# A change to a kernel

A Trainium2 kernel in raw Bass. Each change is traced through the code before it is run; then its result is given, and at the end why.

## The inputs

The reference program's inputs, by name, type and shape:

~~~text
x: float32 [16, 100, 256]
ctx_768: float32 [16, 361, 192]
mask_BxS2_bf1: bool [16, 361]
L0_attn_Wqkv: float32 [768, 256]
L0_attn_bqkv: float32 [768]
L0_attn_Wr: float32 [257, 16]
L0_attn_br: float32 [257]
L0_xattn_W_Q: float32 [256, 256]
L0_xattn_W_K: float32 [192, 256]
L0_xattn_W_V: float32 [192, 256]
L0_xattn_W_O: float32 [256, 256]
L0_xattn_ln_lat_g: float32 [256]
L0_xattn_ln_lat_b: float32 [256]
L0_xattn_ln_in_g: float32 [192]
L0_xattn_ln_in_b: float32 [192]
L0_ffn_U1: float32 [256, 64]
L0_ffn_V1: float32 [64, 1024]
L0_ffn_b1: float32 [1024]
L0_ffn_U2: float32 [1024, 64]
L0_ffn_V2: float32 [64, 256]
L0_ffn_b2: float32 [256]
L1_attn_qkv_w: float32 [768, 256]
L1_attn_qkv_b: float32 [768]
L1_attn_out_w: float32 [256, 256]
L1_attn_out_b: float32 [256]
L1_xattn_Wq: float32 [256, 256]
L1_xattn_Wk: float32 [192, 256]
L1_xattn_Wv: float32 [192, 256]
L1_xattn_Wo: float32 [256, 256]
L1_ffn_router_w: float32 [8, 256]
L1_ffn_router_b: float32 [8]
L1_ffn_w_up: float32 [8, 512, 256]
L1_ffn_w_down: float32 [8, 256, 512]
L1_ffn_shared_w_up: float32 [1, 512, 256]
L1_ffn_shared_w_down: float32 [1, 256, 512]
~~~

## The kernel

This version passes the check below. Parts that the changes do not touch are left out, as marked.

~~~python
from contextlib import ExitStack
import concourse.bass as bass
from concourse import mybir
from concourse.alu_op_type import AluOpType as ALU
ACT = mybir.ActivationFunctionType
AX = mybir.AxisListType.X
F32, BF16, U8 = mybir.dt.float32, mybir.dt.bfloat16, mybir.dt.uint8
F32R = mybir.dt.float32r
B, T, D = 16, 100, 256
S, DC = 361, 192
G = 4
GT = G * T
C = D // 128
CK = DC // 2
JT = [(0, 128), (128, 128), (256, S - 256)]
FF, RANK = 1024, 64
E, F = 8, 512
# ... lines 18 to 22 left out
BIG = 3.3895313892515355e38
EPS = 1e-5
PIECES = [0, 0, 1, 0, 2, 1]
WPIECES = [0, 1, 0, 2, 0, 1]
NSTACK = 16 * len(PIECES)
WSLOTS = 3
# ... lines 29 to 42 stand in the diff
        if name == phase:
            assert i < uses, (ring, phase, i)
            return before + i + 1
        before += uses
    raise KeyError(phase)
S0_STEPS = {(h, s): [(n, 0)] for h in range(4) for s, n in enumerate(("content", "rows"))}
# ... lines 49 to 77 left out
class Self:
    heads, scale, hgs, keys, tiles, lead = 16, 0.25, 4, T, [(0, T)], 2
    def __init__(self, phase, relative, steps, last, then):
        self.p, self.relative, self.steps, self.last, self.then = phase, relative, steps, last, then
class Cross:
    keys, tiles, relative, last = S, JT, False, {}
    def __init__(self, phase, pre, heads, scale, masked, lead, steps):
        self.p, self.pre, self.heads, self.scale, self.masked = phase, pre, heads, scale, masked
        self.hgs, self.lead, self.steps = heads // 4, lead, steps
CROSS1 = Cross("C1", "P1", 8, float(32 ** -0.5), False, 1, C1_STEPS)
CROSS4 = Cross("C4", "P4", 16, 0.25, True, 3, C4_STEPS)
SELF0, SELF3 = Self("S0", True, S0_STEPS, S0_LAST, CROSS1), Self("S3", False, S3_STEPS, S3_LAST, CROSS4)
def beside(L, b, hg, slot):
    found = []
    for name, i in L.steps.get((hg, slot), []):
        if name in ("turn", "keys", "split", "values", "keysb", "mask", "qbd"):
            found += [(name, i, L, b + 1)] if b + 1 < G else []
        elif name in ("stats", "cz", "q"):
            found += [(name, i, L, b + 2)] if b + 2 < G else []
        elif name in ("out", "norm"):
            found += [(name, i, L, b - 1)] if b > 0 else []
        else:
            ahead = 3 if name == "content" else L.lead
            bb, hh = divmod(b * L.hgs + hg + ahead, L.hgs)
            if bb < G:
                found += [(name, 4 * hh + i if name == "head" else hh, L, bb)]
# ... lines 104 to 109 stand in the diff
            return ctx.enter_context(nc.sbuf_tensor(name, shape, dt))
        def sb_both(name, shape):
            with nc.sbuf_tensor(name, shape, F32) as plain:
                pass
            return plain, sb(name + "_r", shape, F32R)
        def sem(name):
            return ctx.enter_context(nc.semaphore(name))
        wqkv = {0: sb("wqkv0", [128, C, 3 * D]), 3: sb("wqkv3", [128, C, 3 * D])}
        bqk = {0: sb("bqk0", [128, 4]), 3: sb("bqk3", [128, 4])}
        bv = {0: sb("bv0", [T, D]), 3: sb("bv3", [T, D])}
# ... lines 120 to 129 left out
        rw, rb = sb("rw", [128, C, E]), sb("rb", [T, E])
# ... lines 131 to 156 left out
        rec = sb("rec", [T, 16])
        o = sb("o", [T, D])
        onT = sb("onT", [128, C, T])
# ... lines 160 to 166 left out
        def region(start, parts, shape, dt):
            size, n = (2 if dt == BF16 else 4), 1
            for s in shape:
                n *= s
            assert start % 4 == 0 and start + n * size <= UNION
            v = (union_r if dt == F32R else union)[0:parts, start // 4:(start + n * size) // 4]
            if dt == BF16:
                v = v.bitcast(dt)
            if len(shape) > 1:
                names = "abcd"[:len(shape)]
                v = v.rearrange(f"p ({' '.join(names)}) -> p {' '.join(names)}",
                                **{k: s for k, s in zip(names, shape)})
            return v
# ... lines 180 to 192 left out
        rowbias = region(26736, T, [2, S], F32)
        colbias = region(29624, 128, [2, 4], F32)
        hid = region(29696, 128, [8, GT], F32)
        ptok = region(0, 128, [GT], F32)
        qtok = region(1600, 128, [GT], F32)
        comb = region(0, T, [12, G, E], F32)
        ctop = region(1536, 128, [GT], F32)
        yT = region(3200, 128, [C, GT], F32)
        wh_slots = [region(6400, 128, [2, 1024], F32R), region(14592, 128, [2, 1024], F32R),
                    qbd_r[:].rearrange("p s n -> p (s n)")[:, 0:2048].rearrange("p (a n) -> p a n", a=2)]
# ... lines 203 to 209 stand in the diff
        k0_dram = nc.dram_tensor("k0_pieces", (3, D, GT), BF16).ap()
        kp_dram = nc.dram_tensor("k_pieces", (2, 3, D, S), BF16).ap()
        qp_dram = nc.dram_tensor("q_pieces", (3, D, GT), BF16).ap()
        banks = {r: [ctx.enter_context(nc.psum_tensor(f"{r}_{i}", [128, 512], F32)) for i in range(n)]
                 for r, n in DEPTH.items()}
        def bank(ring, n):
            return banks[ring][(n - 1) % DEPTH[ring]]
# ... lines 217 to 221 left out
        def gsem(name):
            s = sem(name)
            group_sems.append(s)
            return s
        full = {r: gsem(f"{r}_full") for r in DEPTH}
        done = {r: gsem(f"{r}_done") for r in DEPTH}
# ... lines 228 to 259 left out
        dve_step, pool_step = gsem("dve_step"), gsem("pool_step")
# ... lines 261 to 289 left out
        def q_operands(L, b, c, dst):
            per = L.heads // C
            m = mask16 if per == 8 else mask32
            return (dst[:, b % 2, c * per * T:(c + 1) * per * T].rearrange("p (h t) -> p h t", h=per),
                    qT[:, c, b * T:(b + 1) * T].unsqueeze(1).broadcast_to([128, per, T]), m[:].unsqueeze(2).broadcast_to([128, per, T]))
        def half(k):
            return experts[:, k // 2 % WSLOTS, k % 2 * 1024:(k % 2 + 1) * 1024]
        def wait_half_used(engine, k):
            e = k // 2
            if k % 2:
                engine.wait_ge(down_used, e + 1)
            else:
                engine.wait_ge(full["pb"], nth("pb", "M5", e * FC + FC - 1))
# ... lines 303 to 312 stand in the diff
                sync.dma_start(z[:], a["x"][0:G].rearrange("b t d -> t b d")).then_inc(x_in, 16)
                sync.dma_start(ident[:], a["ident"]).then_inc(w_const, 16)
                sync.dma_start(wqkv[0][:], a["wqkv0"]).then_inc(w_self0, 16)
                sync.dma_start(bqk[0][:], a["bqk0"]).then_inc(w_self0, 16)
                sync.dma_start(bv[0][:], a["bv0"].partition_broadcast(T)).then_inc(w_self0, 16)
# ... lines 318 to 322 left out
            def _(act):
# ... lines 324 to 338 left out
                act.dma_start(colmask[0:S - 256, 2, :], a["maskT"][256:S, :]).then_inc(w_cross4, 16)
# ... lines 340 to 342 left out
                act.dma_start(rb[:], a["rb"].partition_broadcast(T)).then_inc(w_router, 16)
            @block.vector
            def _(dve):
                nc.vector.memset(negones[:], -1.0).then_inc(made, 1)
                nc.vector.memset(rec[:], 1.0).then_inc(y_out, 1)
# ... lines 348 to 371 left out
                nc.vector.tensor_scalar(r, hb, pick[:, 0:1], None, ALU.mult).then_inc(made, 1)
                dve.wait_ge(made, 12)
                nc.vector.scalar_tensor_tensor(out=r2, in0=mb, scalar=pick[:, 1:2], in1=r, op0=ALU.mult, op1=ALU.add).then_inc(made, 1)
                dve.wait_ge(made, 13)
                nc.vector.scalar_tensor_tensor(out=wstack[:], in0=lb, scalar=pick[:, 2:3], in1=r2, op0=ALU.mult, op1=ALU.add).then_inc(made, 1)
                dve.wait_ge(made, 14)
        with nc.Fori(0, B // G, 1) as g:
            with nc.Block() as block:
                @block.sync
                def _(sync):
                    def load_cT(b):
                        src = a["ctxT"][bass.ds(g * G + b, 1)].rearrange("a d s -> (a d) s")
                        sync.dma_start(cT[:, b % 2, :, :], src.rearrange("(k p) s -> p k s", p=CK)).then_inc(cT_in[b % 2], 16)
# ... lines 385 to 394 left out
                    for b in range(G):
                        if b < 2:
                            sync.wait_ge(full["pa"], nth("pa", "S0", 6))
                        else:
                            sync.wait_ge(full["pk1"], kv_fill(CROSS1, b - 2, "pk1", 0))
                            sync.wait_ge(full["pk0"], kv_fill(CROSS1, b - 2, "pk0", 0))
                        src = a["ctx"][bass.ds(g * G + b, 1)].rearrange("a s d -> (a s) d")
                        sync.dma_start(cx[:, b % 2, 0:2, :], src[0:256, :].rearrange("(j p) d -> p j d", p=128)).then_inc(cx_in[b % 2], 16)
                        sync.dma_start(cx[0:S - 256, b % 2, 2, :], src[256:S, :]).then_inc(cx_in[b % 2], 16)
                    sync.wait_ge(full["pk0"], nth("pk0", "X1", 0))
# ... lines 405 to 411 stand in the diff
                        sync.dma_start(kp_dram[b % 2, 0].rearrange("(c p) k -> p c k", p=128), kxTb[:, b % 2, :, 0:S]).then_inc(k_out, 16)
                        for i in range(2):
                            sync.dma_start(kp_dram[b % 2, 1 + i].rearrange("(c p) k -> p c k", p=128), k_low[:, i]).then_inc(k_out, 16)
                        sync.wait_ge(k_out, 48 * (b + 1))
                        if b > 1:
                            sync.wait_ge(full["pb"], pb_exp(CROSS4, b - 2, 3, 2))
                        for s, piece in enumerate(WPIECES):
                            sync.dma_start(k4stack[16 * s:16 * s + 16, b % 2, :, 0:S], kp_dram[b % 2, piece].rearrange("(h d) k -> d h k", d=16)).then_inc(k4_in[b % 2], 16)
                        if b == 0:
# ... lines 421 to 424 left out
                            for part, (t0, t1) in enumerate(((0, T), (T, GT))):
                                for s, piece in enumerate(PIECES):
                                    sync.dma_start(q4stack[16 * s:16 * s + 16, :, t0:t1], qp_dram[piece].rearrange("(h d) t -> d h t", d=16)[:, :, t0:t1]).then_inc(q4_in[part], 16)
                        if b < 2:
                            sync.wait_ge(full["pk1"], kv_fill(CROSS4, b, "pk1", 2))
                            load_cT(b + 2)
                    sync.wait_ge(full["pb"], pb_exp(CROSS4, G - 1, 3, 2))
# ... lines 432 to 436 left out
                    for b in range(G):
                        sync.wait_ge(ln_done, LN["M5"] + b + 1)
                        sync.dma_start(out[bass.ds(g * G + b, 1)].rearrange("a t d -> (a t) d"), x[:, b, :]).then_inc(y_out, 16)
                @block.tensor
                def _(pe):
                    mm = nc.tensor.matmul
                    def claim(ring, n):
                        if n > DEPTH[ring]:
                            pe.wait_ge(done[ring], n - DEPTH[ring])
                        return bank(ring, n)
# ... lines 447 to 483 left out
                    def turn(L, b):
# ... lines 485 to 492 left out
                    def wait_context(L, b):
                        if L is CROSS1:
                            pe.wait_ge(done["pk0"], kv_fill(L, b, "pk0", 0))
                            pe.wait_ge(done["pk1"], kv_fill(L, b, "pk1", 0))
# ... lines 497 to 508 left out
                    def values(L, b, i):
# ... lines 510 to 550 left out
                    def exp_scores(L, b, hg, j):
# ... lines 552 to 558 left out
                        elif L is CROSS4:
# ... lines 560 to 570 left out
                            last.then_inc(full["pb"], 1)
# ... lines 572 to 580 left out
                        mm(p, negones[:, 0:J], dshift[:, d % 4, :], start=False, stop=True).then_inc(full["pb"], 1)
                    def times_v(L, b, hg):
                        d = hg_of(L, b, hg)
                        slot, p = d % 3, bank("po", 1)
                        if hg == 0:
                            n = nth("po", L.p, b)
                            if n > 1:
                                pe.wait_ge(done["po"], n - 1)
# ... lines 589 to 595 stand in the diff
                            for u in range(4):
                                h = 4 * hg + u
                                if isinstance(L, Self):
                                    v = v16[:, b, h, :]
                                else:
                                    v = vx[0:J, b % 2, j, 32 * h:32 * h + 32]
                                last = mm(p[32 * u:32 * u + 32, hg * T:(hg + 1) * T], v, pT[0:J, slot, j, u * T:(u + 1) * T],
                                          start=(j == 0), stop=(j == last_tile), skip_group_check=True)
                        if L is CROSS1:
                            for j, (j0, J) in enumerate(L.tiles):
                                for u in range(4):
                                    last = mm(p[32 * u:32 * u + 32, (2 + hg) * T:(3 + hg) * T], ones32[0:J, :], pT[0:J, slot, j, u * T:(u + 1) * T],
# ... lines 608 to 635 stand in the diff
                                turn(M, bb)
                            elif name == "keys":
                                keys(M, bb, i)
                            elif name == "values":
                                values(M, bb, i)
                            elif name == "content":
                                content(bb, i)
                            elif name == "rows":
                                rows(M, bb, i)
                            elif name == "head":
# ... lines 646 to 677 left out
                    wait_xT("X0")
# ... lines 679 to 683 left out
                    wait_xT("X1")
# ... lines 685 to 689 left out
                    wait_xT("X2")
                    project_T("pk0", nth("pk0", "F2", 0), u1, 0)
                    pe.wait_ge(done["pk0"], nth("pk0", "F2", 0))
                    NF = FF // 128
                    n_po = nth("po", "F2", 0)
                    for i in range(NF + LAG):
                        if i < NF:
                            n = nth("pb", "F2", i)
                            mm(claim("pb", n)[:, 0:GT], v1[:, i * 128:(i + 1) * 128], ptok, start=True, stop=True).then_inc(full["pb"], 1)
                        if i >= LAG:
# ... lines 700 to 702 left out
                            pe.wait_ge(done["pb"], nth("pb", "F2", f))
                            last = mm(bank("po", 1)[:, 0:GT], u2[:, f, :], hid[:, f, :], start=(f == 0), stop=(f == NF - 1))
                    last.then_inc(full["po"], 1)
                    pe.wait_ge(done["po"], n_po)
                    for b in range(G):
                        p = claim("pa", nth("pa", "F2", b))
                        mm(p[0:T, 0:D], qtok[:, b * T:(b + 1) * T], v2[:], start=True, stop=True).then_inc(full["pa"], 1)
                    pe.wait_ge(w_self3, 96)
                    transpose_x("X3", x, ln_done, [LN["F2"] + b + 1 for b in range(G)], range(G))
                    wait_xT("X3")
                    self_project(3, SELF3)
                    attention(SELF3, 3, "X4", x, ln_done, [LN["S3"] + b + 1 for b in range(G)])
                    transpose_x("X4", x, ln_done, [LN["S3"] + b + 1 for b in range(G)], [3])
                    wait_xT("X4")
                    for i in range(C):
                        project_T(*q_fill(CROSS4, i), wq[4], 128 * i)
                    attention(CROSS4, 4, "X5", x, ln_done, [LN["C4"] + b + 1 for b in range(G)])
# ... lines 720 to 733 stand in the diff
                            e, f = divmod(i, FC)
                            if f == 0:
                                pe.wait_ge(half_lo, 2 * e + 1)
                            p = claim("pb", nth("pb", "M5", i))
                            steps = [(w.rearrange("p (c f) -> p c f", c=C)[:, c, f * 128:(f + 1) * 128], x_parts[:, x, c, :])
# ... lines 739 to 741 left out
                            last.then_inc(full["pb"], 1)
# ... lines 743 to 757 left out
                        if i == FC:
                            pe.wait_ge(comb_made, 1)
                            p = claim("pk0", nth("pk0", "M5", 0))
                            for b in range(G):
                                last = nc.tensor.transpose(p[0:E, b * T:(b + 1) * T], comb[:, 11, b, :], ident[0:T, 0:T])
                            last.then_inc(full["pk0"], 1)
                            pe.wait_ge(done["pk0"], nth("pk0", "M5", 0))
                        if i % FC == 0 and 0 < i < chunks:
                            e = i // FC - 1
                            if e > 0:
                                pe.wait_ge(gated, FC * e)
                            else:
# ... lines 770 to 778 stand in the diff
                @block.scalar
                def _(act):
                    fn = nc.scalar.activation
                    def copy_xT(ph):
                        n = nth("pk0", ph, 0)
                        act.wait_ge(full["pk0"], n)
                        fn(xT[:, 0, :], bank("pk0", n)[:, 0:GT], ACT.Copy).then_inc(done["pk0"], 1)
                    def project_q(L):
                        for c in range(C):
                            ring, n = q_fill(L, c)
                            act.wait_ge(full[ring], n)
                            if L is CROSS4:
                                fn(pieces[:, 0, c, :], bank(ring, n)[:, 0:GT], ACT.Copy).then_inc(q_high, 1)
                            fn(qT[:, c, :], bank(ring, n)[:, 0:GT], ACT.Copy).then_inc(done[ring], 1)
# ... lines 793 to 795 left out
                    def self_project(li, L):
                        for i in range(4):
                            n = nth("pk0", L.p, i)
                            act.wait_ge(full["pk0"], n)
                            dst = (qT if i < C else kT)[:, i % C, :]
                            fn(dst, bank("pk0", n)[:, 0:GT], ACT.Identity, bias=bqk[li][:, i:i + 1]).then_inc(done["pk0"], 1)
                    def steps_beside(L, b, hg, slot):
                        for name, i, M, bb in beside(L, b, hg, slot):
                            if name == "turn":
                                n = kv_fill(M, bb, "pk0", 0)
                                act.wait_ge(full["pk0"], n)
                                fn(cT[:, bb % 2, 0, :], bank("pk0", n)[0:CK, 0:S], ACT.Identity, bias=in_gb[:, 2:3], scale=in_gb[:, 0:1]).then_inc(done["pk0"], 1)
                            elif name == "keys" and M is CROSS4:
# ... lines 809 to 812 left out
                                fn(kxTb[:, bb % 2, i, 0:S], bank("pk0", n)[:, 0:S], ACT.Copy).then_inc(k_high, 1)
                            elif name == "values":
                                J = JT[i][1]
                                n = kv_fill(M, bb, "pk1", (1 if M is CROSS1 else 0) + i)
                                act.wait_ge(full["pk1"], n)
                                src = bank("pk1", n)[0:J, 0:D]
                                if M is CROSS1:
                                    fn(vx[0:J, bb % 2, i, 0:D], src, ACT.Copy).then_inc(done["pk1"], 1)
# ... lines 821 to 824 left out
                            elif name == "split":
                                act.wait_ge(done["pk0"], kv_fill(M, bb, "pk0", i))
                                fn(k_low[:, 0, i, :], k_rest[:, i, :], ACT.Copy).then_inc(k_mid, 1)
                            elif name == "keys":
                                n = kv_fill(M, bb, "pk0", (1 if M is CROSS1 else 0) + i)
                                act.wait_ge(full["pk0"], n)
                                fn(kxT[:, bb % 2, i, :], bank("pk0", n)[:, 0:S], ACT.Copy).then_inc(done["pk0"], 1)
                    def attention(L):
                        for u in range(G * L.hgs):
# ... lines 834 to 837 left out
                            for j, (j0, J) in enumerate(L.tiles):
                                n = pb_exp(L, b, hg, j)
                                act.wait_ge(full["pb"], n)
                                src, dst = bank("pb", n)[0:J, 0:4 * T], pT[0:J, d % 3, j, :]
                                scale = 1.0 if L.relative else L.scale
                                if L is CROSS4:
                                    if hg == 0 and j == 0:
                                        act.wait_ge(bias_made, 3 * b + 3)
                                    fn(dst, src, ACT.Exp, bias=colbias[0:J, b % 2, j:j + 1], scale=scale).then_inc(done["pb"], 1)
                                else:
                                    fn(dst, src, ACT.Exp, scale=scale).then_inc(done["pb"], 1)
# ... lines 849 to 853 left out
                    def heads_out(L, b):
                        act.wait_ge(pv_done, hg_of(L, b, L.hgs - 1) + 1)
                        fn(oT[:].rearrange("p h t -> p (h t)"), bank("po", 1)[:, 0:4 * T], ACT.Copy).then_inc(done["po"], 1)
# ... lines 857 to 864 left out
                    for k in range(1, 13, 2):
                        n = nth("pb", "S0", k // 2)
                        act.wait_ge(full["pb"], n)
                        fn(pos[:, :, 8 * k:8 * k + 8], bank("pb", n)[0:T, :].rearrange("p (i m) -> p m i", i=8), ACT.Copy).then_inc(done["pb"], 1)
# ... lines 869 to 872 left out
                    fn(xT[:, 0, :], bank("pk0", n)[:, 0:GT], ACT.Identity, bias=lat_gb[:, 2:3], scale=lat_gb[:, 0:1]).then_inc(done["pk0"], 1)
# ... lines 874 to 879 left out
                    fn(ptok, bank("pk0", n)[:, 0:GT], ACT.Copy).then_inc(done["pk0"], 1)
                    for i in range(FF // 128):
                        n = nth("pb", "F2", i)
                        act.wait_ge(full["pb"], n)
                        fn(hid[:, i, :], bank("pb", n)[:, 0:GT], ACT.Gelu_apprx_tanh, bias=b1c[:, i:i + 1]).then_inc(done["pb"], 1)
                    act.wait_ge(full["po"], 1)
                    fn(qtok, bank("po", 1)[:, 0:GT], ACT.Identity, bias=one64[:]).then_inc(done["po"], 1)
# ... lines 887 to 895 left out
                    act.wait_ge(done["pk1"], nth("pk1", "X5", 0))
                    act.wait_ge(done["pk0"], nth("pk0", "X5", 0))
# ... lines 898 to 903 left out
                    for i in range(NE * FC + 1):
                        if i < NE * FC:
                            if i == FC + 1:
                                n = nth("pk0", "M5", 0)
                                act.wait_ge(full["pk0"], n)
                                fn(ctop[0:E, :], bank("pk0", n)[0:E, 0:GT], ACT.Copy).then_inc(done["pk0"], 1)
                            n = nth("pb", "M5", i)
                            act.wait_ge(full["pb"], n)
                            fn(hid[:, i % 4, :], bank("pb", n)[:, 0:GT], ACT.Silu).then_inc(done["pb"], 1)
                        if i > 0:
                            if i - 1 < FC:
                                act.wait_ge(done["pb"], nth("pb", "M5", i - 1))
# ... lines 916 to 923 left out
                def _(pool):
# ... lines 925 to 929 left out
                    def q_bf16(L, b):
                        if b > 1:
                            pool.wait_ge(full["pa"], pa_max(L, b - 2, L.heads - 1))
                        else:
                            pool.wait_ge(qbdb_made, QBDB[L.p] + 2)
                        for c in range(C):
                            nc.gpsimd.tensor_tensor(*q_operands(L, b, c, qbdb), ALU.mult).then_inc(qbdb_made, 1)
                    def diagonal_shifts(L, b, hg):
                        d = hg_of(L, b, hg)
                        if d >= 4:
                            for_L, bb, hh = owner(d - 4)
                            pool.wait_ge(full["pb"], pb_exp(for_L, bb, hh, len(for_L.tiles) - 1))
                        pool.wait_ge(done["pa"], pa_max(L, b, 4 * hg + 3 if isinstance(L, Cross) else hg))
                        dst = dshift[:, d % 4, :].rearrange("p (h t) -> p h t", h=4)
                        i3 = ident[0:T, 0:T].unsqueeze(1).broadcast_to([T, 4, T])
                        m = shift[:, b % 2, 4 * hg:4 * hg + 4].unsqueeze(2).broadcast_to([T, 4, T])
                        nc.gpsimd.tensor_tensor(dst, i3, m, ALU.mult).then_inc(dshift_made, 1)
# ... lines 947 to 951 left out
                    def inverse_std(what, b):
# ... lines 953 to 955 left out
                        nc.gpsimd.tensor_scalar(vare[0:P, r % 4, 0:n], mv[0:P, r % 4, 0:n, 1], EPS, None, ALU.add).then_inc(pool_step, 1)
# ... lines 957 to 959 left out
                    def attention(L):
# ... lines 961 to 970 left out
                        for u in range(G * L.hgs):
# ... lines 972 to 988 left out
                            if L is CROSS1 and hg == 0 and b + 1 < G:
                                if b > 0:
                                    pool.wait_ge(full["pb"], pb_exp(L, b - 1, L.hgs - 1, len(L.tiles) - 1))
# ... lines 992 to 1002 left out
                    pool.wait_ge(pv_done, hg_of(CROSS1, G - 1, 1) + 1)
# ... lines 1004 to 1014 left out
                def _(dve):
# ... lines 1016 to 1021 left out
                    def copy_xT(ph):
                        n = nth("pk1", ph, 0)
                        dve.wait_ge(full["pk1"], n)
                        v.tensor_copy(xT[:, 1, :], bank("pk1", n)[:, 0:GT]).then_inc(done["pk1"], 1)
                    def moments(src, what, b):
                        r = ASK[(what, b)]
                        then(v.bn_stats(bn6[0:T, r % 4, :], src))
                        v.bn_aggr(mv[0:T, r % 4, 0, :], bn6[0:T, r % 4, :]).then_inc(var_made, 1)
                    def normalised(dst, src, what, b, signal):
                        r = ASK[(what, b)]
                        dve.wait_ge(rstd_made, r + 1)
                        v.tensor_scalar(dst, src, mv[0:T, r % 4, 0, 0:1], rstd[0:T, r % 4, 0:1], ALU.subtract, ALU.mult).then_inc(signal, 1)
                    def split(src, last_copy, dst, made):
                        dve.wait_ge(done["pk0"], last_copy)
                        then(v.tensor_copy(dst[:, 0], src[:]))
                        then(v.tensor_tensor(rest[:], src[:], dst[:, 0], ALU.subtract))
# ... lines 1038 to 1044 stand in the diff
                        else:
                            ins.then_inc(done[ring], 1)
                            dve.wait_ge(done[ring], ring_n)
                    def sums_and_norms(ph, first):
                        for b in range(G + 1):
                            if b < G:
                                n = nth("pa", ph, first + b)
                                if b > 1:
                                    dve.wait_ge(ln_done, LN[ph] + b - 1)
                                dve.wait_ge(full["pa"], n)
                                add_x(bank("pa", n)[0:T, 0:D], b, n, "pa")
                                moments(y[:, b % 2, :], ph, b)
                            if b > 0:
                                normalised(x[:, b - 1, :], y[:, (b - 1) % 2, :], ph, b - 1, ln_done)
                    def self_values(li, L):
                        for b in range(G):
                            n = nth("pk1", L.p, b)
                            dve.wait_ge(full["pk1"], n)
                            v.tensor_tensor(v16[:, b, :, 0:16], bank("pk1", n)[0:T, 0:D].rearrange("p (h d) -> p h d", h=16),
                                            bv[li][:].rearrange("p (h d) -> p h d", h=16), ALU.add).then_inc(done["pk1"], 1)
# ... lines 1065 to 1079 left out
                    def turned(L, b):
                        n = kv_fill(L, b, "pk1", 0)
                        dve.wait_ge(full["pk1"], n)
                        v.tensor_scalar(cT[:, b % 2, 1, :], bank("pk1", n)[0:CK, 0:S], in_gb[:, 1:2], in_gb[:, 3:4], ALU.mult, ALU.add).then_inc(done["pk1"], 1)
                    def keys_bf16(L, b):
                        dve.wait_ge(done["pk0"], kv_fill(L, b, "pk0", USES["pk0"][L.pre] - 1))
                        v.tensor_copy(kxTb[:, b % 2, :, 0:S], kxT[:, b % 2, :, :]).then_inc(kTb_made, 1)
                    def mask_bias(b, batch):
                        row = rowmask[:, bass.ds(batch * S, S)]
                        v.tensor_scalar(rowbias[:, b % 2, :], row, 1.0, BIG, ALU.subtract, ALU.mult).then_inc(bias_made, 1)
                        for P, j0, j1 in ((128, 0, 2), (S - 256, 2, 3)):
                            col = colmask[0:P, j0:j1, bass.ds(batch, 1)].rearrange("p j a -> p (j a)")
                            v.tensor_scalar(colbias[0:P, b % 2, j0:j1], col, 1.0, BIG * CROSS4.scale, ALU.subtract, ALU.mult).then_inc(bias_made, 1)
                    def q_bf16(L, b, chunks=range(C)):
                        for c in chunks:
# ... lines 1095 to 1097 left out
                            v.tensor_tensor(*q_operands(L, b, c, qbdb), ALU.mult).then_inc(qbdb_made, 1)
# ... lines 1099 to 1104 left out
                    def content(b, hg):
                        n = pa_content(b, hg)
                        dve.wait_ge(full["pa"], n)
                        v.scalar_tensor_tensor(
                            out=s0[:, b % 2, 4 * hg:4 * hg + 4, :], in0=bank("pa", n)[0:T, 0:4 * T].rearrange("p (h t) -> p h t", h=4), scalar=SELF0.scale,
                            in1=pos.rearrange("p (h b) t -> p h b t", b=G)[:, 4 * hg:4 * hg + 4, b, :],
                            op0=ALU.mult, op1=ALU.add).then_inc(done["pa"], 1)
                    def wait_shift(L, b):
                        if b > 1:
                            dve.wait_ge(dshift_made, hg_of(L, b - 2, L.hgs - 1) + 1)
                    def row_maxima(L, b, hg):
# ... lines 1116 to 1119 left out
                        v.tensor_reduce(shift[:, b % 2, 4 * hg:4 * hg + 4], bank("pa", n)[0:T, 0:4 * T].rearrange("p (h t) -> p h t", h=4), AX, ALU.max).then_inc(done["pa"], 1)
                    def head_maxima(L, b, h):
                        if h == 0:
                            wait_shift(L, b)
                            if L.masked:
                                dve.wait_ge(bias_made, 3 * b + 3)
                        n = pa_max(L, b, h)
# ... lines 1127 to 1141 stand in the diff
                                heads = p[:, 0:D].rearrange("p (h d) -> p h d", h=H)
                            else:
# ... lines 1144 to 1164 stand in the diff
                    def steps_beside(L, b, hg, slot):
                        for name, i, M, bb in beside(L, b, hg, slot):
                            if name == "turn":
                                turned(M, bb)
                            elif name == "keys" and M is CROSS4:
                                dve.wait_ge(k_high, 2 * bb + i + 1)
                                n = kv_fill(M, bb, "pk0", i)
                                v.tensor_tensor(k_rest[:, i, :], bank("pk0", n)[:, 0:S], kxTb[:, bb % 2, i, 0:S], ALU.subtract).then_inc(done["pk0"], 1)
                            elif name == "split":
# ... lines 1174 to 1187 left out
                            elif name == "q" and M is SELF3:
                                dve.wait_ge(full["pa"], pa_max(M, bb - 2, 3))
                                q_bf16(M, bb)
                            elif name == "qbd":
                                if bb > 1:
                                    dve.wait_ge(full["pb"], pb_exp(M, bb - 2, 3, 0))
                                block_diagonal(M, bb)
                            elif name == "mask":
                                if bb > 1:
                                    dve.wait_ge(done["pb"], pb_exp(M, bb - 2, M.hgs - 1, 2))
# ... lines 1198 to 1202 left out
                    def attention(L):
# ... lines 1204 to 1242 left out
                        if L is SELF0:
# ... lines 1244 to 1249 left out
                            dve.wait_ge(ln_done, LN["C1"])
# ... lines 1251 to 1260 left out
                    for b in range(G):
                        n = nth("pk1", "S0", b)
                        dve.wait_ge(full["pk1"], n)
                        v.tensor_tensor(v16[:, b, :, 0:16], bank("pk1", n)[0:T, 0:D].rearrange("p (h d) -> p h d", h=16),
                                        bv[0][:].rearrange("p (h d) -> p h d", h=16), ALU.add).then_inc(done["pk1"], 1)
# ... lines 1266 to 1268 left out
                    for k in range(0, 13, 2):
# ... lines 1270 to 1272 left out
                        v.tensor_copy(pos[:, :, 8 * k:8 * k + w], bank("pa", n)[0:T, 0:64 * w].rearrange("p (i m) -> p m i", i=w)).then_inc(done["pa"], 1)
                    dve.wait_ge(done["pa"], nth("pa", "S0", 6))
                    dve.wait_ge(done["pb"], nth("pb", "S0", 5))
# ... lines 1276 to 1279 left out
                    v.tensor_scalar(xT[:, 1, :], bank("pk1", n)[:, 0:GT], lat_gb[:, 1:2], lat_gb[:, 3:4], ALU.mult, ALU.add).then_inc(done["pk1"], 1)
# ... lines 1281 to 1286 left out
                    dve.wait_ge(done["pk0"], nth("pk0", "S3", 3))
                    v.tensor_copy(kTb[:], kT[:]).then_inc(kTb_made, 1)
                    attention(SELF3)
                    dve.wait_ge(w_cross4, 112)
                    mask_bias(0, g * G)
                    copy_xT("X4")
                    attention(CROSS4)
                    copy_xT("X5")
                    dve.wait_ge(done["pk0"], nth("pk0", "X5", 0))
                    dve.wait_ge(done["pk1"], nth("pk1", "X5", 0))
# ... lines 1297 to 1311 stand in the diff
                    dve.wait_ge(exp_made, 1)
                    ranks = rank8[:].unsqueeze(1).broadcast_to([T, G, E])
                    def pick_first(src, dst, t):
                        then(v.tensor_reduce(top[:, t:t + 4], src, AX, ALU.max))
                        then(v.tensor_tensor(c[8], src, over_e(top[:, t:t + 4]), ALU.is_equal))
                        then(v.tensor_tensor(c[9], c[8], ranks, ALU.mult))
                        then(v.tensor_reduce(top[:, t + 4:t + 8], c[9], AX, ALU.max))
                        then(v.tensor_tensor(dst, c[9], over_e(top[:, t + 4:t + 8]), ALU.is_equal))
# ... lines 1320 to 1327 left out
                    v.tensor_tensor(c[11], c[7], over_e(top[:, 24:28]), ALU.mult).then_inc(comb_made, 1)
                    for i in range(NE * FC + 1):
                        if FC <= i < NE * FC:
                            e = i // FC - 1
                            if i % FC == 0:
                                dve.wait_ge(full["pk1"], nth("pk1", "M5", e))
                            dve.wait_ge(done["pb"], nth("pb", "M5", i))
                            v.tensor_tensor(hid[:, i % 4, :], hid[:, i % 4, :], bank("pk1", 1)[:, 0:GT], ALU.mult).then_inc(gated, 1)
                        if i > 0:
                            h = hid[:, (i - 1) % 4, :]
# ... lines 1338 to 1347 stand in the diff
            nc.all_engine_barrier()
        nc.sync.wait_ge(y_out, 16 * B + 1)
        nc.sync.wait_ge(x_in, 16 * (B // G + 1))
def kernel(**inputs):
    import numpy as np
# ... lines 1353 to 1355 left out
    i = {k: np.asarray(v) for k, v in inputs.items()}
# ... lines 1357 to 1420 left out
~~~

## The check

Each version is built for the chip and then run in the instruction-level simulator with its race detector on. The run must end, and the outputs must be finite and agree with the reference within bounds. A version can fail by a data race, a semaphore race, a deadlock, NaN or inf, wrong values, a read of memory that it has not written, or a refusal by the build. The simulator fills memory that was never written with NaN and refuses most reads of bytes that still belong to an earlier tile.

## Change 1, to the kernel above

~~~diff
--- before.py
+++ after.py
@@ -29,14 +29,13 @@
 LAG = 3
 USES = {
     "pk0": dict(X0=1, S0=4, P1=3, X1=1, C1=1 + 9, X2=1, F2=1, X3=1, S3=4, P4=2, X4=1, C4=1 + 6, X5=1, M5=1),
-    "pk1": dict(X0=1, S0=4, P1=4, X1=1, C1=1 + 12, X2=1, X3=1, S3=4, P4=3, X4=1, C4=1 + 9, X5=1, M5=E),
-    "pa": dict(S0=7 + 32, C1=32, F2=4, S3=16, C4=64, M5=2 + 4),
+    "pk1": dict(X0=1, S0=4, X1=1, C1=1, X2=1, X3=1, S3=4, X4=1, C4=1, X5=1, M5=E),
+    "pa": dict(S0=7 + 32 + 1, C1=32 + 3, F2=4, S3=16 + 3, C4=64 + 3, M5=1 + 2 + 4),
     "pb": dict(S0=6 + 16, C1=24, F2=8, S3=16, C4=48, M5=NE * FC),
     "po": dict(S0=4, C1=4, F2=1, S3=4, C4=4),
-    "ps": dict(S0=4, C1=12, S3=12, C4=12, M5=1),
     "pv": dict(S0=16, C1=8, S3=16, C4=16),
 }
-DEPTH = {"pa": 2, "pb": 2, "pk0": 1, "pk1": 1, "po": 1, "ps": 1}
+DEPTH = {"pa": 3, "pb": 2, "pk0": 1, "pk1": 1, "po": 1}
 def nth(ring, phase, i):
     before = 0
     for name, uses in USES[ring].items():
@@ -104,6 +103,31 @@
     if b == G - 1:
         found += [(name, i, L.then, 0) for name, i in L.last.get((hg, slot), [])]
     return found
+def side_fills(L):
+    fills = []
+    for u in range(G * L.hgs):
+        for slot in range(len(L.tiles) + 1):
+            for name, i, M, b in beside(L, u // L.hgs, u % L.hgs, slot):
+                if name == "turn":
+                    fills.append(("context", M.p, b, 0))
+                elif name == "values":
+                    fills.append(("context", M.p, b, i + (1 if M is CROSS1 else 0)))
+                elif name == "out":
+                    fills.append(("out", M.p, b, i))
+    return fills
+SIDE = {L.p: (USES["pk1"][L.p], side_fills(L)) for L in (SELF0, CROSS1, SELF3, CROSS4)}
+for phase, (_, fills) in SIDE.items():
+    USES["pk1"][phase] += len(fills)
+def side_fill(*what):
+    for phase, (first, fills) in SIDE.items():
+        if what in fills:
+            return nth("pk1", phase, first + fills.index(what))
+    raise KeyError(what)
+def out_fill(L, b, part):
+    if b < G - 1:
+        return "pk1", side_fill("out", L.p, b, part)
+    parts = 1 if L.relative else 3
+    return "pa", nth("pa", L.p, USES["pa"][L.p] - parts + part)
 def decoder(nc, a, out):
     with ExitStack() as ctx:
         def sb(name, shape, dt=F32):
@@ -203,7 +227,7 @@
         x_parts = region(22784, 128, [2, C, GT], F32R)
         hid_hi = region(36096, 128, [4, GT], F32R)
         hid_lo = region(29696, 128, [4, GT], F32R)
-        masked = sb("masked", [T, 2, S])
+        masked = region(29696, T, [DEPTH["pa"], S], F32)
         pieces = pT[:, 0].rearrange("p a n -> p (a n)").bitcast(BF16).rearrange("p (s c t) -> p s c t", s=3, c=C)
         rest = pT[:, 1, 0:C, :]
         k0_pieces = pT[:, 2].rearrange("p a n -> p (a n)").bitcast(BF16).rearrange("p (s c t) -> p s c t", s=3, c=C)
@@ -303,10 +327,13 @@
         def half_parts(k):
             return wh_slots[k // 2 % WSLOTS][:, k % 2, :], experts_r[:, k // 2 % WSLOTS, k % 2 * 1024:(k % 2 + 1) * 1024]
         def kv_fill(L, b, ring, i):
-            per = USES[ring][L.pre]
+            if ring == "pk1":
+                return side_fill("context", L.p, b, i)
             if b == 0:
                 return nth(ring, L.pre, i)
-            return nth(ring, L.p, 1 + (b - 1) * per + i)
+            return nth(ring, L.p, 1 + (b - 1) * USES[ring][L.pre] + i)
+        def last_values(L, b):
+            return kv_fill(L, b, "pk1", 3 if L is CROSS1 else 2)
         with nc.Block() as block:
             @block.sync
             def _(sync):
@@ -405,7 +432,7 @@
                     sync.wait_ge(full["pk1"], nth("pk1", "X1", 0))
                     sync.dma_start(z[:], a["x"][bass.ds((g + 1) % (B // G) * G, G)].rearrange("b t d -> t b d")).then_inc(x_in, 16)
                     for b in range(2):
-                        sync.wait_ge(full["pk1"], kv_fill(CROSS1, b + 2, "pk1", USES["pk1"]["P1"] - 1))
+                        sync.wait_ge(full["pk1"], last_values(CROSS1, b + 2))
                         load_cT(b)
                     for b in range(G):
                         sync.wait_ge(k_split, 2 * b + 2)
@@ -589,7 +616,7 @@
                             if isinstance(L, Self):
                                 pe.wait_ge(done["pk1"], nth("pk1", L.p, G - 1))
                             else:
-                                pe.wait_ge(done["pk1"], kv_fill(L, b, "pk1", USES["pk1"][L.pre] - 1))
+                                pe.wait_ge(done["pk1"], last_values(L, b))
                         last_tile = len(L.tiles) - 1
                         for j, (j0, J) in enumerate(L.tiles):
                             pe.wait_ge(done["pb"], pb_exp(L, b, hg, j))
@@ -608,28 +635,29 @@
                                               start=(j == 0), stop=(j == last_tile), skip_group_check=True)
                         last.then_inc(pv_done, 1)
                     def epilogue(L, li, b, part):
-                        per = 1 if L.relative else 3
                         if part == 0:
-                            n = nth("ps", L.p, per * b)
-                            p = claim("ps", n)
+                            ring, n = out_fill(L, b, 0)
+                            p = claim(ring, n)
                             pe.wait_ge(done["po"], nth("po", L.p, b))
                             for i in range(4):
                                 last = nc.tensor.transpose(p[0:T, i * 128:(i + 1) * 128], oT[:, i, :], ident[:, :])
-                            last.then_inc(full["ps"], 1)
+                            last.then_inc(full[ring], 1)
                         elif L.relative:
                             return
                         elif part == 1:
-                            n = nth("ps", L.p, per * b + 1)
-                            p = claim("ps", n)
+                            ring, n = out_fill(L, b, 1)
+                            pe.wait_ge(done[ring], out_fill(L, b, 0)[1])
+                            p = claim(ring, n)
                             for c in range(C):
                                 last = nc.tensor.transpose(p[:, c * T:(c + 1) * T], o[:, c * 128:(c + 1) * 128], ident[0:T, 0:T])
-                            last.then_inc(full["ps"], 1)
+                            last.then_inc(full[ring], 1)
                         else:
-                            n = nth("ps", L.p, per * b + 2)
-                            p = claim("ps", n)
+                            ring, n = out_fill(L, b, 2)
+                            pe.wait_ge(done[ring], out_fill(L, b, 1)[1])
+                            p = claim(ring, n)
                             for c in range(C):
                                 last = mm(p[0:T, 0:D], onT[:, c, :], wo[li][:, c, :], start=(c == 0), stop=(c == C - 1))
-                            last.then_inc(full["ps"], 1)
+                            last.then_inc(full[ring], 1)
                     def steps_beside(L, li, b, hg, slot):
                         for name, i, M, bb in beside(L, b, hg, slot):
                             if name == "turn":
@@ -720,14 +748,14 @@
                     pe.wait_ge(w_router, 48)
                     transpose_x("X5", x, ln_done, [LN["C4"] + b + 1 for b in range(G)], [3])
                     wait_xT("X5")
-                    n = nth("ps", "M5", 0)
-                    p = claim("ps", n)
+                    n = nth("pa", "M5", 0)
+                    p = claim("pa", n)
                     for b in range(G):
                         for k in range(C):
                             last = mm(p[0:T, b * E:(b + 1) * E], xT[:, k, b * T:(b + 1) * T], rw[:, k, :], start=(k == 0), stop=(k == C - 1))
-                    last.then_inc(full["ps"], 1)
+                    last.then_inc(full["pa"], 1)
                     pe.wait_ge(x_lo, 1)
-                    yb = [claim("pa", nth("pa", "M5", i)) for i in range(C)]
+                    yb = [claim("pa", nth("pa", "M5", 1 + i)) for i in range(C)]
                     chunks = NE * FC
                     for i in range(chunks + LAG):
                         if i < chunks:
@@ -770,9 +798,9 @@
                                 pe.wait_ge(done["pk1"], nth("pk1", "X5", 0))
                             mm(bank("pk1", 1)[:, 0:GT], sele[:, e, :], ctop, start=True, stop=True).then_inc(full["pk1"], 1)
                     for i in range(C):
-                        pe.wait_ge(done["pa"], nth("pa", "M5", i))
+                        pe.wait_ge(done["pa"], nth("pa", "M5", 1 + i))
                     for b in range(G):
-                        p = claim("pa", nth("pa", "M5", C + b))
+                        p = claim("pa", nth("pa", "M5", 1 + C + b))
                         for c in range(C):
                             last = nc.tensor.transpose(p[0:T, c * 128:(c + 1) * 128], yT[:, c, b * T:(b + 1) * T], ident[:, :])
                         last.then_inc(full["pa"], 1)
@@ -1038,7 +1066,7 @@
                         then(v.tensor_copy(dst[:, 1], rest[:]))
                         v.tensor_tensor(dst[:, 2], rest[:], dst[:, 1], ALU.subtract).then_inc(made, 1)
                         dve.wait_ge(made, 1)
-                    def add_x(src, b, ring_n=None, ring="ps", residual=None):
+                    def add_x(src, b, ring_n=None, ring=None, residual=None):
                         ins = v.tensor_tensor(y[:, b % 2, :], src, (x if residual is None else residual)[:, b, :], ALU.add)
                         if ring_n is None:
                             then(ins)
@@ -1127,15 +1155,14 @@
                         dve.wait_ge(full["pa"], n)
                         src, dst = bank("pa", n)[0:T, 0:S], shift[:, b % 2, h:h + 1]
                         if L.masked:
-                            v.tensor_tensor_reduce(masked[:, h % 2, :], src, rowbias[:, b % 2, :], 1.0, -3.4e38, ALU.add, ALU.max, dst).then_inc(done["pa"], 1)
+                            v.tensor_tensor_reduce(masked[:, n % DEPTH["pa"], :], src, rowbias[:, b % 2, :], 1.0, -3.4e38, ALU.add, ALU.max, dst).then_inc(done["pa"], 1)
                         else:
                             v.tensor_reduce(dst, src, AX, ALU.max).then_inc(done["pa"], 1)
                     def epilogue(L, b, part):
-                        per = 1 if L.relative else 3
                         if part == 0:
-                            n = nth("ps", L.p, per * b)
-                            dve.wait_ge(full["ps"], n)
-                            p = bank("ps", n)[0:T, :]
+                            ring, n = out_fill(L, b, 0)
+                            dve.wait_ge(full[ring], n)
+                            p = bank(ring, n)[0:T, :]
                             H = L.heads
                             if L is CROSS1:
                                 sums = p.rearrange("p (i r) -> p i r", r=32)[:, 8:16, 0]
@@ -1144,21 +1171,21 @@
                                 sums = p.rearrange("p (i r) -> p i r", r=32)[:, :, 16]
                                 heads = p.rearrange("p (i r) -> p i r", r=32)[:, :, 0:16]
                             then(v.reciprocal(rec[:, 0:H], sums))
-                            v.tensor_tensor(o[:].rearrange("p (h d) -> p h d", h=H), heads, rec[:, 0:H].unsqueeze(2).broadcast_to([T, H, D // H]), ALU.mult).then_inc(done["ps"], 1)
+                            v.tensor_tensor(o[:].rearrange("p (h d) -> p h d", h=H), heads, rec[:, 0:H].unsqueeze(2).broadcast_to([T, H, D // H]), ALU.mult).then_inc(done[ring], 1)
                             if L.relative:
-                                dve.wait_ge(done["ps"], n)
+                                dve.wait_ge(done[ring], n)
                                 add_x(o[:], b, residual=z)
                                 moments(y[:, b % 2, :], L.p, b)
                         elif L.relative:
                             return
                         elif part == 1:
-                            n = nth("ps", L.p, per * b + 1)
-                            dve.wait_ge(full["ps"], n)
-                            v.tensor_copy(onT[:].rearrange("p c t -> p (c t)"), bank("ps", n)[:, 0:C * T]).then_inc(done["ps"], 1)
+                            ring, n = out_fill(L, b, 1)
+                            dve.wait_ge(full[ring], n)
+                            v.tensor_copy(onT[:].rearrange("p c t -> p (c t)"), bank(ring, n)[:, 0:C * T]).then_inc(done[ring], 1)
                         else:
-                            n = nth("ps", L.p, per * b + 2)
-                            dve.wait_ge(full["ps"], n)
-                            add_x(bank("ps", n)[0:T, 0:D], b, n)
+                            ring, n = out_fill(L, b, 2)
+                            dve.wait_ge(full[ring], n)
+                            add_x(bank(ring, n)[0:T, 0:D], b, n, ring)
                             if L is SELF3:
                                 then(v.tensor_tensor(y[:, b % 2, :], y[:, b % 2, :], bo3[:], ALU.add))
                             moments(y[:, b % 2, :], L.p, b)
@@ -1297,15 +1324,15 @@
                     dve.wait_ge(pv_done, hg_of(CROSS4, G - 1, 3) + 1)
                     dve.wait_ge(x_hi, 1)
                     v.tensor_tensor(x_parts[:, 1], xT[:], x_parts[:, 0].bitcast(F32), ALU.subtract).then_inc(x_lo, 1)
-                    n = nth("ps", "M5", 0)
-                    dve.wait_ge(full["ps"], n)
+                    n = nth("pa", "M5", 0)
+                    dve.wait_ge(full["pa"], n)
                     dve.wait_ge(w_router, 48)
                     c = [comb[:, i, :, :] for i in range(12)]
                     def over_e(ap):
                         return ap.unsqueeze(2).broadcast_to([T, G, E])
-                    v.tensor_tensor(c[0], bank("ps", n)[0:T, 0:G * E].rearrange("p (b e) -> p b e", b=G),
-                                    rb[:].unsqueeze(1).broadcast_to([T, G, E]), ALU.add).then_inc(done["ps"], 1)
-                    dve.wait_ge(done["ps"], n)
+                    v.tensor_tensor(c[0], bank("pa", n)[0:T, 0:G * E].rearrange("p (b e) -> p b e", b=G),
+                                    rb[:].unsqueeze(1).broadcast_to([T, G, E]), ALU.add).then_inc(done["pa"], 1)
+                    dve.wait_ge(done["pa"], n)
                     top = comb[:, 10, :, :].rearrange("p b e -> p (b e)")
                     then(v.tensor_reduce(top[:, 0:4], c[0], AX, ALU.max))
                     v.tensor_tensor(c[1], c[0], over_e(top[:, 0:4]), ALU.subtract).then_inc(logit_made, 1)
@@ -1338,10 +1365,10 @@
                             dve.wait_ge(hid_hi_made, i)
                             v.tensor_tensor(hid_lo[:, (i - 1) % 4, :], h, hid_hi[:, (i - 1) % 4, :].bitcast(F32), ALU.subtract).then_inc(hid_lo_made, 1)
                     for i in range(C):
-                        n = nth("pa", "M5", i)
+                        n = nth("pa", "M5", 1 + i)
                         dve.wait_ge(full["pa"], n)
                         v.tensor_copy(yT[:, i, :], bank("pa", n)[:, 0:GT]).then_inc(done["pa"], 1)
-                    sums_and_norms("M5", C)
+                    sums_and_norms("M5", 1 + C)
             nums = [s.num for s in group_sems]
             assert max(nums) - min(nums) == len(nums) - 1
             nc.gpsimd.sem_clear(range(min(nums), max(nums) + 1))
~~~

### Trace

1. Hunks in order.
- USES/DEPTH: ring `ps` goes, `pa` gets 3 banks; `pk1` drops P1/P4 and its fixed C1/C4 counts; `pa` gains 1/3/3/3/1 uses.
- `side_fills`, `SIDE`, `side_fill`, `out_fill`: number `pk1` fills by walking `beside`.
- `masked`: from its own tensor [T,2,S] to union bytes from 29696, shape [3,S].
- `kv_fill`, `last_values`; one sync wait and one PE wait renamed.
- PE `epilogue`: ring from `out_fill`, two new waits on `done[ring]`.
- Router and M5 indices shift by one on `pa`.
- DVE `add_x`, `head_maxima`, `epilogue`, router and M5 tail follow.

2. PSUM space. Before: 2+2+1+1+1+1 = 8 banks. After: 3+2+1+1+1 = 8. Each is [128,512] F32, one 2 KiB bank, so the total fits. `full` and `done` are made per key of DEPTH, so the semaphore range stays contiguous.

3. Does the numbering cover every name? `SIDE` takes first = 4 for S0 (the four value fills `nth("pk1","S0",b)`), 1 for C1, 4 for S3, 1 for C4, before the `+=`. The dictionary is fully built before the counts grow. CROSS1 b=0 context comes from `L.last` of SELF0, at `b == G - 1`; later b from "turn" and "values" with b+1. `kv_fill(CROSS1,b,"pk1",0)` is the turn, 1..3 the values, and `last_values` gives 3. For CROSS4 the values are 0..2, and it gives 2. These agree with the old P1=4 and P4=3. The step tables themselves are left out, so that every name occurs in them is not visible; the old count 1+12 = 1+3*4 is what three further batches give.

4. "out" for SELF0: PE returns without a fill for parts 1 and 2 of a relative L, while `side_fills` counts every "out". Would a listed part 1 leave a hole in `full["pk1"]`? Only if S0_STEPS has "out" with i > 0. That table is left out; the verdict cannot rest on it.

5. Order of `pk1` fills on the PE. `beside` yields the same list to PE, ACT, DVE and to `side_fills`, in slots 0..len(tiles). S0_STEPS keeps an entry in slot 1 for a Self with one tile, which fits that range. The claim with depth 1 waits `done["pk1"] >= n-1`, so successive fills are serial whichever of ACT ("values") or DVE ("turn", "out") releases them. The increments of `done["pk1"]` by two engines are therefore totally ordered, and no wait can be met by the wrong one.

6. Why is b=3 on `pa`? Its index is USES - parts + part, the last of the phase. Could a head of the next phase be filled earlier? CROSS1's q comes from x after S0's norms, as X1 must be copied first, so its heads follow S0's last epilogue. The same holds for CROSS4 after SELF3. Inside C1, 32 heads take indices 0..31 and the outs 32..34; C4 64..66; S3 16..18; S0 39. All heads of b=3 precede its times_v, and so its epilogue.

7. Could X4 transposes for b=0..2 lie in `pk1` while an "out" is filled? `transpose_x("X4", ..., [3])` runs after `attention`, so the first three batches are transposed inside it. X4's number follows all of S3's side fills. The batch 2 result is ready only after "out" of b=2, which sits in b=3's units; the only remaining epilogue, b=3, uses `pa` and leaves that bank alone. The exact place of the transposes is left out. Emission after the loop agrees with the numbering.

8. Read after write on `o` and `onT`. With depth 1, the old claim of part 1 implied that part 0 was done. Now three `pa` banks would not imply it: claim n+1 waits n-2. The new line `pe.wait_ge(done[ring], out_fill(L, b, 0)[1])` supplies it, and the DVE increment sits on the `tensor_tensor` that writes `o`. Part 2 waits for part 1, whose `tensor_copy` writes `onT`. Closed on both rings.

9. `masked` slots. Formerly slot h%2 matched depth 2. Now slot n%3: fills n and n-3 share bytes; PE claims n after `done["pa"] >= n-3`, and DVE waits `full["pa"] >= n`. The write of n-3 is complete first. Trip n, n+1, n+2 use three slots. With h%2 kept this would have raced; the line changed accordingly.

10. `masked` bytes. 3*361*4 = 4332, so 29696..34028; the union must reach 42496 for `hid`. `rowbias` 26736..29624 and `colbias` 29624..29656 end below it. `x_parts` ends at 29184 and the second `wh_slots` at 22784. `hid` overlaps: F2's last PE reads precede `done["po"]`, x of F2 and then S3, so the first C4 head is later. In M5, ACT writes `hid` after `full["pb"]`, and PE fills that after `claim("pa", M5 1)` with `done["pa"] >= n-3`. That target is C4's second out, past the last head. Regions at lines 180 to 192 are left out; the printed C4 layout ends at 29656.

11. Operand legality: `tensor_tensor_reduce` reads one tensor from PSUM and one from SBUF, and writes SBUF; both SBUF operands start at partition 0. The PSUM page allows one PSUM tensor input, so it is legal. Part 0 transposes write 4*128 = 512 F32 columns, exactly one bank.

12. M5. Router n0, yb n0+1 and n0+2, then four from n0+3: 7 = 1+2+4. Three consecutive fills occupy three distinct banks, so yb accumulates undisturbed. Before the tail, PE waits both yb `done` values; `sums_and_norms("M5", 1 + C)` uses indices 3..6. The DVE order is router, yb, tail, the same.

13. Depth 3 elsewhere: does any consumer lean on depth 2? `content` writes `s0`, and a later fill uses it. With content three ahead and rows two ahead, rows(u) is about content(u)+3 except in the last unit, where no content is left ahead, and claim waits n-3, for most units content(u). That still covers it there, but in the last unit the claim does not, so an explicit wait must; the PE lines are left out. In `sums_and_norms`, `y[:, b % 2]` is guarded by `ln_done`, not by the ring. All `done["pa"]` increments are on DVE, a strict FIFO by the TensorE page's queue depths, in fill order.

14. Deadlock. An "out" claim in `pk1` may wait for ACT's "values" copy in an earlier step. ACT reaches it after exps whose scores PE issued before, as the older values-after-values claim already needed. Of other engines' work, DVE's epilogue for b < G - 1 waits only PE fills that precede in the shared list. `heads_out` waits `pv_done` of the previous batch, which PE passed already. No cycle appears in the printed lines.

15. Weighing. No printed line gives a fault. The riskiest new access is `masked` in the union with three slots, closed by `masked[:, n % DEPTH["pa"], :]` together with the claim; next is `o` read through `pa`, closed by the added wait. The residue is in left-out lines: step tables, PE `rows`, and the place of the transposes. The forecast is that the version passes.

Verdict before the run: it passes the check (chance of passing: 75 in 100).

### Result

The version passed the check.

## Why change 1 passed

A near version failed with a data race:

~~~text
RaceCondition: Single-core race (core 0)
WRITE(o) without proper synchronization with prior op READ(o) which is PE instruction #743, but this WRITE is only synchronized with PE instructions through #740.
Prior Instruction I-1504 :  PE Matmult wait:S[pa_done]>=71 out=[dt.float32@pa_1_set:[[512, 128], [1, 100]]] in=[dt.float32@ident_set:[[128, 100], [1, 100]], dt.float32@o_set:[[256, 100], [1, 128]]] start_tensor_calc=True stop_tensor_calc=True is_transpose=True tile_size=(128, 128) tile_position=(0, 0) 
[cut]
~~~

From that version to this one:

~~~diff
--- before.py
+++ after.py
@@ -228,5 +228,5 @@
         hid_hi = region(36096, 128, [4, GT], F32R)
         hid_lo = region(29696, 128, [4, GT], F32R)
-        masked = sb("masked", [T, 2, S])
+        masked = region(29696, T, [DEPTH["pa"], S], F32)
         pieces = pT[:, 0].rearrange("p a n -> p (a n)").bitcast(BF16).rearrange("p (s c t) -> p s c t", s=3, c=C)
         rest = pT[:, 1, 0:C, :]
@@ -647,4 +647,5 @@
                         elif part == 1:
                             ring, n = out_fill(L, b, 1)
+                            pe.wait_ge(done[ring], out_fill(L, b, 0)[1])
                             p = claim(ring, n)
                             for c in range(C):
@@ -653,4 +654,5 @@
                         else:
                             ring, n = out_fill(L, b, 2)
+                            pe.wait_ge(done[ring], out_fill(L, b, 1)[1])
                             p = claim(ring, n)
                             for c in range(C):
@@ -1154,5 +1156,5 @@
                         src, dst = bank("pa", n)[0:T, 0:S], shift[:, b % 2, h:h + 1]
                         if L.masked:
-                            v.tensor_tensor_reduce(masked[:, h % 2, :], src, rowbias[:, b % 2, :], 1.0, -3.4e38, ALU.add, ALU.max, dst).then_inc(done["pa"], 1)
+                            v.tensor_tensor_reduce(masked[:, n % DEPTH["pa"], :], src, rowbias[:, b % 2, :], 1.0, -3.4e38, ALU.add, ALU.max, dst).then_inc(done["pa"], 1)
                         else:
                             v.tensor_reduce(dst, src, AX, ALU.max).then_inc(done["pa"], 1)
~~~

The easiest place to break was the order between `o` being written and `o` being transposed for the last batch. With ring `ps` at depth 1, the claim for part 1 waited for part 0's `done`, and that increment sits on the `tensor_tensor` that writes `o`. On `pa`, now depth 3, the claim for fill n waits only for n - 3.

`pa` has 40 uses in S0 and 35 in C1, so CROSS1's batch 3 outs are fills 73, 74 and 75. Part 1 is fill 74: its claim waits for 71, and its bank is (74 - 1) % 3 = 1. The near version's message shows exactly `wait:S[pa_done]>=71`, `pa_1` and a read of `o`.

The part of the message shown here does not name the write's instruction. Likely it is part 0's `tensor_tensor`, ordered only after part 0's transposes through `full`, while PE already reads `o`. `pe.wait_ge(done[ring], out_fill(L, b, 0)[1])` raises the wait to 73 and closes this. On `pk1`, depth 1 still gives the order through the claim.

The deciding rule comes from the code (`claim` waits n - DEPTH) and is confirmed by the message.

On a chip. No chip run of this version is shown, and a pass in the simulator leaves that open.

The trace in hindsight. The forecast was right. Step 8 decided it: "claim n+1 waits n-2" is the gap that the message prints as 71 for fill 74, and it names the wait that closes it. Step 15 ranks `o` second among the risks, yet it is the one a run shows failing. Steps 3, 4, 7, 10, 13 and 14 leaned on left-out lines: the step tables, the place of the X4 transposes, other regions and the PE side of `rows`. The pass settles these doubts for the simulator only. Step 9's "would have raced" has no run of its own: the near message names only `o`.

To carry over. When uses move from a ring of depth 1 to a deeper one, check each buffer whose order came only from the claim's wait on the previous fill, and find the explicit wait that replaces it.
